# A change to a kernel

A Trainium2 kernel in raw Bass. Each change is traced through the code before it is run; then its result is given, and at the end why.

## The inputs

The reference program's inputs, by name, type and shape:

~~~text
L0_attn_hidden_states: float32 [1, 1024, 512]
L0_attn_Wq: float32 [4096, 512]
L0_attn_bq: float32 [4096]
L0_attn_Wk: float32 [1024, 512]
L0_attn_bk: float32 [1024]
L0_attn_Wv: float32 [1024, 512]
L0_attn_bv: float32 [1024]
L0_attn_Wo: float32 [512, 4096]
L0_attn_M: float32 [8, 128, 128]
L0_attn_z: float32 [8, 128]
L0_ffn_ln_w: float32 [512]
L0_ffn_gate_w: float32 [1792, 512]
L0_ffn_up_w: float32 [1792, 512]
L0_ffn_down_w: float32 [512, 1792]
L1_attn_Wqkv: float32 [512, 544]
L1_attn_Wo: float32 [512, 512]
L1_ffn_base_W: float32 [512, 512]
L1_ffn_gate_W: float32 [28, 512]
L1_ffn_lora_A: float32 [28, 8, 512]
L1_ffn_lora_B: float32 [28, 512, 8]
~~~

## The kernel

This version passes the check below. Parts that the changes do not touch are left out, as marked.

~~~python
from contextlib import ExitStack
import numpy as np
import concourse.bass as bass
from concourse import mybir
F32 = mybir.dt.float32
F32R = mybir.dt.float32r
BF16 = mybir.dt.bfloat16
U32 = mybir.dt.uint32
ALU = mybir.AluOpType
ACT = mybir.ActivationFunctionType
X = mybir.AxisListType.X
P = 128
S = 1024
HID = 512
NT = S // P
KC = HID // P
BANK = 512
LN_EPS = 1e-5
H0, D0, G0 = 8, 128, 4
DEN_EPS = 1e-6
INNER = 1792
NJ = INNER // P
RMS_EPS = 1e-5
HALF = 4
WCH = 2 * KC * P + HID
GW, UW, DW = 0, KC * P, 2 * KC * P
RAW_BUFS = 3
WO_BUFS = 4
HEADS_AT = (0, 2, 5, 8)
WBUFS = 3
H1, D1 = 32, 16
PAIRS = H1 // 2
SCALE = float(D1) ** -0.5
STK = 64
BIAS_ROWS = 6
QHI, QLO = BIAS_ROWS, BIAS_ROWS + 2 * D1
VW = 32
S1_BUFS, S2_BUFS, P_BUFS = 3, 2, 12
LEAD, DELAY = 2, 3
EARLY_FROM = 3
NE, RANK, SCALING = 28, 8, 2.0
ER = NE * RANK
LG = NE + ER
PHASES = 4
def split12(v):
    v = np.asarray(v, np.float32)
    hi = ((v.view(np.uint32) + np.uint32(0x800)) & np.uint32(0xFFFFF000)).view(np.float32)
    return hi, (v - hi).astype(np.float32)
def constants():
    slopes = ((2.0 ** (-(2.0 ** -2.0))) ** np.arange(1, H1 + 1, dtype=np.float64)).astype(np.float32)
# ... lines 51 to 62 left out
    later = np.where(c[None, :] > c[:, None], np.float32(-1e30), np.float32(0))
    masks = np.stack([np.eye(P, dtype=np.float32), later, later.T])
    return {
        "c_ident": np.eye(P, dtype=np.float32),
        "c_masks": masks.transpose(1, 0, 2),
        "c_qbias": q_bias,
        "c_kbias": k_bias,
        "c_w0": w0,
        "c_iota": np.tile(np.arange(NE, dtype=np.float32), (P, 1)),
    }
def score_pieces(t):
    kw = (t + 1) * P
    out = []
    if kw <= BANK:
        n = BANK // kw
        for j in range(0, PAIRS, n):
            out += [(p, j, n, 0, kw, 0) for p in range(2)]
    else:
        rest = kw - BANK
        n = BANK // rest
# ... lines 83 to 86 left out
def row_maxima_order():
    order = []
    for t in range(NT):
        items = [(t, n) for n in range(len(score_pieces(t)))]
        if t == 1 or t >= 3:
            order += items[:DELAY] + [(t - 1, len(score_pieces(t - 1)))] + items[DELAY:]
        else:
            order += items
        if t in (1, NT - 1):
            order.append((t, len(items)))
    return order
def attention_slots():
# ... lines 99 to 106 left out
    left = [item for item in row_maxima_order() if item[0] >= 2]
    due = [left.index((t, len(score_pieces(t)))) + 1 if t >= 2 else 0 for t in range(NT)]
    done, credit = 0, 0.0
    for n in range(4 * (start[NT - 1] - LEAD)):
        even = max((due[t] - done) / (4 * (start[t] - LEAD) - n) for t in range(2, NT) if 4 * (start[t] - LEAD) > n)
        credit += even
        take = min(int(credit + 1e-6), len(left))
        credit -= take
        slots[n // 4][3][n % 4] = left[:take]
        left = left[take:]
        done += take
    for last in left:
        slots[start[NT - 1] - LEAD][3][0].append(last)
    enter, busy, at = [], set(), 0
    for t in range(NT):
        at = max(at, (t + 1) * (t + 2) - 1 + 2)
# ... lines 123 to 127 left out
        at = max(enter[t] + 8, start[NT - 1])
        while at in busy:
# ... lines 130 to 132 left out
    for t in range(NT):
        slots[(t + 1) * (t + 2) + 1][4][0].append((t, "copy"))
        if t < NT - 1:
# ... lines 136 to 138 left out
            steps3 = (("stats3", -1, 1), ("norm3", 0, 0), ("turn3", 0, 4), ("high3", 1, 1), ("low3", 1, 3))
        else:
            steps = (("turn0", 0, 4), ("norm0", 0, 4), ("turn1", 1, 4), ("norm1", 1, 4), ("turn2", 2, 4),
                     ("high", 2, 4), ("low", 2, 4), ("project0", 3, 4), ("project1", 3, 4), ("project2", 3, 4),
                     ("project3", 3, 4), ("stats", 3, 4), ("apply", 4, 0))
            steps3 = (("stats3", -2, 4), ("norm3", -1, 4), ("turn3", 0, 4), ("high3", 0, 4), ("low3", 0, 4))
        for step, after, place in steps:
            slots[enter[t] + after][4][place].append((t, step))
        for step, after, place in steps3:
# ... lines 148 to 150 left out
def build(nc, A, out):
    ctx = ExitStack()
    with ctx:
        def sb(name, shape, dt=F32):
            return ctx.enter_context(nc.sbuf_tensor(name, shape, dt))
        def sem(name):
            return ctx.enter_context(nc.semaphore(name))
        def sems(name, n):
            return [sem(f"{name}{i}") for i in range(n)]
# ... lines 160 to 165 left out
        ident = sb("ident", [P, P])
        masks = sb("masks", [P, 3, P], BF16)
        w0 = sb("w0", [P, NT, 2, PAIRS])
        kbias = sb("kbias", [P, NT, BIAS_ROWS])
# ... lines 170 to 187 left out
        kib = 1024
        b_at = nc.sbuf_base
        c_at = b_at + 32 * kib + 512
        room = 158 * kib + 512
        sb("arena", [P, room // 4])
        def at(name, start, kb, shape, dt=F32):
            size = int(np.prod(shape[1:])) * mybir.dt.size(dt)
            assert start + int(kb * kib) + size <= b_at + room, (name, start + kb * kib + size - b_at - room)
            return nc.alloc_sbuf_tensor_at(name, shape, dt, offset=start + int(kb * kib))
        mt_hi = at("mt_hi", b_at, 0, [P, KC, S], F32R)
        mt_lo = at("mt_lo", b_at, 16, [P, KC, S], F32R)
        we_hi = at("we_hi", b_at, 0, [P, KC, HID + LG], F32R)
        we_lo = at("we_lo", b_at, 12, [P, KC, HID + LG], F32R)
        lb_hi = at("lb_hi", b_at, 24, [ER // 2, 2, HID], F32R)
        lb_lo = at("lb_lo", b_at, 28, [ER // 2, 2, HID], F32R)
        wq_hi = at("wq_hi", c_at, 0, [P, KC, H0 * D0], F32R)
        wq_lo = at("wq_lo", c_at, 16, [P, KC, H0 * D0], F32R)
        wo0_raw = at("wo0_raw", b_at, 0, [P, WO_BUFS, G0, HID])
        m_raw = at("m_raw", c_at, 40, [P, H0, D0])
        m_hi = at("m_hi", c_at, 44, [P, H0, D0], F32R)
        m_lo = at("m_lo", c_at, 48, [P, H0, D0], F32R)
        wsum_hi = at("wsum_hi", c_at, 36, [P, 2, HID], F32R)
        wsum_lo = at("wsum_lo", c_at, 52, [P, 2, HID], F32R)
        bq_b = at("bq_b", c_at, 58, [P, H0 * D0])
        z_b = at("z_b", c_at, 62, [P, H0 * D0])
        q0 = at("q0", c_at, 66, [P, H0 * D0])
        e0 = at("e0", c_at, 70, [P, H0 * D0])
        sig = at("sig", c_at, 74, [P, 2, H0 * D0])
        prod = at("prod", c_at, 82, [P, H0 * D0])
        sigt_hi = at("sigt_hi", c_at, 86, [P, H0, P], F32R)
        sigt_lo = at("sigt_lo", c_at, 90, [P, H0, P], F32R)
        mw_hi = at("mw_hi", c_at, 94, [P, H0, HID], F32R)
        mw_lo = at("mw_lo", c_at, 110, [P, H0, HID], F32R)
        wq_raw = at("wq_raw", c_at, 110, [P, KC, H0 * D0])
        mask_raw = at("mask_raw", c_at, 94, [P, 3, P])
        wf_hi = at("wf_hi", c_at, 0, [P, WBUFS, WCH], F32R)
        wf_lo = at("wf_lo", c_at, 18, [P, WBUFS, WCH], F32R)
        wf_raw = at("wf_raw", c_at, 36, [P, RAW_BUFS, WCH])
        silu = at("silu", c_at, 58, [P, 2, HALF * P])
        hid = at("hid", c_at, 62, [P, 2, HALF * P])
        hid_hi = at("hid_hi", c_at, 66, [P, 2, HALF * P], F32R)
        hid_lo = at("hid_lo", c_at, 70, [P, 2, HALF * P], F32R)
        wkv_raw = at("wkv_raw", c_at, 80, [P, KC, HID + 2 * D1])
        wkv_hi = at("wkv_hi", c_at, 89, [P, KC, HID + 2 * D1], F32R)
# ... lines 232 to 250 left out
        psum = ctx.enter_context(nc.psum_tensor("psum", [P, 8, BANK], F32))
        TR = [psum[:, b, :] for b in (6, 7, 6, 4)]
        Q0, SIGT, Y0 = psum[:, 0:2, :], psum[:, 2:4, :], [psum[:, 4, :], psum[:, 5, :]]
        GATE, UP, Y1 = psum[:, 0, :], psum[:, 1, :], psum[:, 2:6, :]
        QP, KVP, STKT = [psum[:, 0, :], psum[:, 1, :]], psum[:, 7, 0:2 * D1], [psum[:, 4, :], psum[:, 5, :]]
        S1 = [psum[:, b, :] for b in (2, 3, 7)]
        S2 = [psum[:, b, :] for b in range(4)]
        PV, BG = psum[:, 5:7, :], psum[:, 4, :]
        O3, L3 = [psum[:, b, :] for b in (0, 1, 5, 6)], [psum[:, 2, 0:LG], psum[:, 3, 0:LG]]
        HT = psum[:, 7, 0:2 * P]
        x_in = sems("x_in", NT)
        id_in, mask_in, bz_in, m_in, tab_in, lnw_in = map(sem, ("id_in", "mask_in", "bz_in", "m_in", "tab_in", "lnw_in"))
        wq_in = sems("wq_in", KC)
        wo0_in = sems("wo0_in", WO_BUFS)
        wf_in = sems("wf_in", RAW_BUFS)
        wkv_in, wo1_in, lb_in = sem("wkv_in"), sem("wo1_in"), sem("lb_in")
# ... lines 267 to 272 left out
        dve_step, act_step, pool_step = sem("dve_step"), sem("act_step"), sem("pool_step")
        mask_ready, mhalf_ready = sem("mask_ready"), sem("mhalf_ready")
        wq_hi_ready, wq_ready, m_hi_ready, m_ready = map(sem, ("wq_hi_ready", "wq_ready", "m_hi_ready", "m_ready"))
        wsum_hi_ready, mw_done, mw_hi_ready, mw_ready = map(
            sem, ("wsum_hi_ready", "mw_done", "mw_hi_ready", "mw_ready"))
        q0_done, q0_ready, q0_exp, q0_relu, sig_ready, prod_ready, den_ready, sig_scaled = map(
            sem, ("q0_done", "q0_ready", "q0_exp", "q0_relu", "sig_ready", "prod_ready", "den_ready", "sig_scaled"))
        sigt_done, sigt_hi_ready, sigt_ready = map(sem, ("sigt_done", "sigt_hi_ready", "sigt_ready"))
        wf_hi_ready, wf_ready, g_done, u_done, silu_ready, hid_f_ready, hid_hi_ready, hid_ready, down_done = map(
            sem, ("wf_hi_ready", "wf_ready", "g_done", "u_done", "silu_ready", "hid_f_ready", "hid_hi_ready",
                  "hid_ready", "down_done"))
        wsum_ready, wsum_lo_ready = sems("wsum_ready", 2), sems("wsum_lo_ready", 2)
        wkv_hi_ready, wkv_ready, wo1_hi_ready, wo1_ready = map(
            sem, ("wkv_hi_ready", "wkv_ready", "wo1_hi_ready", "wo1_ready"))
# ... lines 287 to 309 left out
        def s1_bank(use):
            return S1[use % (S1_BUFS if use >= s1_first else 2)]
        def s2_bank(use):
            return S2[use % (S2_BUFS if use < last_use else 4)]
        def cols(t):
            return slice(t * P, (t + 1) * P)
        def tile_transpose(p, t):
            if p in (1, 2):
                return mt_hi[:, :, cols(t)], mt_lo[:, :, cols(t)]
            if p == 3:
                return qt[:, 0:KC, cols(t)], qt[:, KC:2 * KC, cols(t)]
            return nt_hi[:, t % 2], nt_lo[:, t % 2]
        def delta_of(p, t):
            if p == 1 and t % HALF >= 2:
                return nx[:, 1, t % 2, :]
            return (delta3 if p == 3 else delta)[:, t % 2, :]
        def f32(ap):
            return ap.bitcast(F32)
        block = ctx.enter_context(nc.Block())
        @block.sync
        def _(sp):
# ... lines 331 to 336 left out
            sp.dma_start(z_b[:], A["z"].broadcast_to([P, H0 * D0])).then_inc(bz_in, 16)
            sp.dma_start(mask_raw[:], A["c_masks"]).then_inc(mask_in, 16)
            sp.dma_start(m_raw[:], A["m"]).then_inc(m_in, 16)
            sp.dma_start(lnw[:], A["lnw"].broadcast_to([P, HID])).then_inc(lnw_in, 16)
            for h in range(H0):
                if h < NT - 2:
                    sp.dma_start(x[:, h + 2, :], A["x"][0, (h + 2) * P:(h + 3) * P, :]).then_inc(x_in[h + 2], 16)
                if h >= WO_BUFS:
                    sp.wait_ge(wsum_lo_ready[h % 2], (h - WO_BUFS) // 2 + 1)
                sp.dma_start(wo0_raw[:, h % WO_BUFS], A["wo0"][h].rearrange("p (g n) -> p g n", g=G0))\
                  .then_inc(wo0_in[h % WO_BUFS], 16)
            sp.dma_start(kbias[:], A["c_kbias"]).then_inc(tab_in, 16)
            sp.dma_start(w0[:], A["c_w0"]).then_inc(tab_in, 16)
# ... lines 350 to 391 left out
        def _(dve):
            steps = [0]
            def link(ins):
                steps[0] += 1
                ins.then_inc(dve_step, 1)
                dve.wait_ge(dve_step, steps[0])
            def stats(kind, i, src, ready):
                link(dve.bn_stats(bn[:, kind, i, :], src))
                link(dve.bn_aggr(mv[:, kind, i, :], bn[:, kind, i, :]))
                v = mv[:, kind, i, 1:2]
                if kind == 0 and i // NT == 1:
                    ins = dve.tensor_scalar(ve[:, kind, i:i + 1], v, 1.0 + RMS_EPS, LN_EPS * RMS_EPS, ALU.mult, ALU.add)
                else:
                    ins = dve.tensor_scalar(ve[:, kind, i:i + 1], v, LN_EPS, None, ALU.add)
                ins.then_inc(ready, 1)
            def pre_stats(p, t):
                if p == 0:
                    dve.wait_ge(x_in[t], 16)
                else:
                    dve.wait_ge(x_ready[p - 1], t + 1)
                stats(0, p * NT + t, x[:, t, :], pre_var[p])
            def pre_norm(p, t):
                i = p * NT + t
                dve.wait_ge(pre_rstd[p], t + 1)
                if t >= 2:
                    dve.wait_ge(tr_done[p], t - 1)
                dve.tensor_scalar(nx[:, int(p == 1), t % 2, :], x[:, t, :], mv[:, 0, i, 0:1], rstd[:, 0, i:i + 1],
                                  ALU.subtract, ALU.mult).then_inc(nx_unscaled if p == 1 else nx_ready[p], 1)
            def pre_lo(p, t):
                hi, lo = tile_transpose(p, t)
                dve.wait_ge(nt_hi_ready[p], t + 1)
                dve.tensor_tensor(lo, TR[p].rearrange("p (k n) -> p k n", k=KC), f32(hi), ALU.subtract)\
                   .then_inc(nt_ready[p], 1)
            def post_stats(p, t, y):
                dve.wait_ge(y_done[p], t + 1)
                stats(1, p * NT + t, y, post_var[p])
            def wq_low(k):
                dve.wait_ge(wq_hi_ready, k + 1)
                dve.tensor_tensor(wq_lo[:, k, :], wq_raw[:, k, :], f32(wq_hi[:, k, :]), ALU.subtract)\
                   .then_inc(wq_ready, 1)
            def wo_sum(h):
                dve.wait_ge(wo0_in[h % WO_BUFS], 16 * (h // WO_BUFS + 1))
                w = wo0_raw[:, h % WO_BUFS]
                link(dve.tensor_tensor(w[:, 0:2], w[:, 0:2], w[:, 2:4], ALU.add))
                dve.tensor_tensor(w[:, 0], w[:, 0], w[:, 1], ALU.add).then_inc(wsum_ready[0], 1)
            def wo_low(h):
                dve.wait_ge(wsum_hi_ready, h + 1)
                if h >= 2:
                    dve.wait_ge(mw_done, h - 1)
                dve.tensor_tensor(wsum_lo[:, h % 2], wo0_raw[:, h % WO_BUFS, 0], f32(wsum_hi[:, h % 2]), ALU.subtract)\
                   .then_inc(wsum_lo_ready[0], 1)
            def mw_low(h):
                dve.wait_ge(mw_hi_ready, h + 1)
                dve.tensor_tensor(mw_lo[:, h, :], Y0[h % 2], f32(mw_hi[:, h, :]), ALU.subtract).then_inc(mw_ready, 1)
            def q_bias(t):
                dve.wait_ge(q0_done, t + 1)
                if t == 0:
                    dve.wait_ge(bz_in, 32)
                if t:
                    dve.wait_ge(q0_exp, t)
                    dve.wait_ge(q0_relu, t)
                dve.tensor_tensor(q0[:], Q0.rearrange("p a n -> p (a n)"), bq_b[:], ALU.add).then_inc(q0_ready, 1)
            def sigma(t):
                dve.wait_ge(q0_exp, t + 1)
                dve.wait_ge(q0_relu, t + 1)
                if t >= 2:
                    dve.wait_ge(sigt_done, t - 1)
                dve.scalar_tensor_tensor(sig[:, t % 2, :], e0[:], 1.0, q0[:], ALU.min, ALU.add).then_inc(sig_ready, 1)
            def denominator(t):
                dve.wait_ge(prod_ready, t + 1)
                link(dve.tensor_reduce(den[:, t, 0, :], prod[:].rearrange("p (h d) -> p h d", h=H0), X, ALU.add))
                link(dve.tensor_scalar(den[:, t, 1, :], den[:, t, 0, :], DEN_EPS, None, ALU.add))
                dve.reciprocal(den[:, t, 2, :], den[:, t, 1, :]).then_inc(den_ready, 1)
            def sig_low(t):
                dve.wait_ge(sigt_hi_ready, t + 1)
                dve.tensor_tensor(sigt_lo[:], SIGT.rearrange("p a (h n) -> p (a h) n", h=H0 // 2), f32(sigt_hi[:]),
                                  ALU.subtract).then_inc(sigt_ready, 1)
            def hidden(c):
                dve.wait_ge(silu_ready, c + 1)
                dve.wait_ge(u_done, c + 1)
                if c >= 2:
                    dve.wait_ge(hid_ready, c - 1)
                dve.tensor_tensor(hid[:, c % 2, :], silu[:, c % 2, :], UP, ALU.mult).then_inc(hid_f_ready, 1)
            def hidden_low(c):
                dve.wait_ge(hid_hi_ready, c + 1)
                dve.tensor_tensor(hid_lo[:, c % 2, :], hid[:, c % 2, :], f32(hid_hi[:, c % 2, :]), ALU.subtract)\
                   .then_inc(hid_ready, 1)
            pre_stats(0, 0)
            pre_norm(0, 0)
            pre_stats(0, 1)
            wq_low(0)
            pre_lo(0, 0)
            pre_norm(0, 1)
            for k in range(1, KC):
                wq_low(k)
            pre_lo(0, 1)
            for i in range(NT + 2):
                if i == NT + 1:
                    hidden(0)
                if 3 <= i:
                    pre_stats(1, i - 3)
                if i + 2 < NT:
                    pre_stats(0, i + 2)
                if 3 <= i:
                    pre_norm(1, i - 3)
                first, last = (HEADS_AT[i], HEADS_AT[i + 1]) if i < 3 else (0, 0)
                if i == 0:
                    wo_sum(0)
                    wo_low(0)
                if i == 1:
                    wo_low(2)
                    wo_sum(4)
                if i == 2:
                    wo_low(6)
                if i == 0:
                    dve.wait_ge(mask_in, 16)
                    dve.tensor_copy(masks[:], mask_raw[:]).then_inc(mask_ready, 1)
                if i < NT:
                    q_bias(i)
                if i + 2 < NT:
                    pre_norm(0, i + 2)
                if i < NT:
                    sigma(i)
                for h in range(first, last):
                    mw_low(h)
                    if h == 1:
                        wo_sum(2)
                    if h == 2:
                        wo_low(4)
                    if h == 3:
                        wo_sum(6)
                if 2 <= i:
                    post_stats(0, i - 2, Y0[i % 2])
                if 3 <= i:
                    pre_lo(1, i - 3)
                if i + 2 < NT:
                    pre_lo(0, i + 2)
                if 1 <= i <= NT:
                    sig_low(i - 1)
                if i < NT:
                    denominator(i)
            def y1(t):
                return Y1[:, t % HALF, :]
            hidden_low(0)
            for c in range(1, 2 * NJ):
                turned = c - NJ - 4
                hidden(c)
                if c == 1:
                    pre_stats(1, NT - 1)
                if 0 <= turned + 1 < HALF:
                    pre_norm(2, turned + 1)
                if 0 <= turned < HALF:
# ... lines 544 to 556 left out
            def q_low(t):
                dve.wait_ge(q_hi_ready, t + 1)
                s = qs[:, t % 2, :, :]
                dve.scalar_tensor_tensor(s[:, :, QLO:QLO + D1], QP[t % 2].rearrange("p (h d) -> p h d", d=D1), SCALE,
                                         f32(s[:, :, QHI:QHI + D1]), ALU.mult, ALU.subtract).then_inc(qs_ready, 1)
            def k_low(t):
                dve.wait_ge(k_hi_ready, t + 1)
                for r in range(2):
                    ins = dve.tensor_tensor(ks[:, t % 2, r, QHI + D1:QLO], KVP[:, 0:D1],
                                            f32(ks[:, t % 2, r, QHI:QHI + D1]), ALU.subtract)
                    ins.then_inc(ks_ready, 1)
            def q_turned(t, g):
                dve.wait_ge(qtr_done, 4 * t + g + 1)
                dve.tensor_copy(qt[:, 4 * g:4 * g + 4, cols(t)],
                                STKT[g % 2].rearrange("p (j n) -> p j n", j=4)).then_inc(qt_dve, 1)
            def row_maxima(t, n):
                b = t % 2
                use = s1_use[t, n]
                if n < len(pieces[t]):
# ... lines 576 to 586 left out
                    if (t + 1) * P > BANK:
                        link(dve.tensor_tensor(wshift[:, b, 0, :], rowmax[:, b, 0, :], rowmax[:, b, 1, :], ALU.max))
                        m = wshift[:, b, 0, :]
                    link(dve.tensor_tensor(wshift[:, b, 1, :], w0[:, t, :], m, ALU.subtract))
                    w = wshift[:, b, 1, :]
                    link(dve.tensor_copy(shift[:, b, :, 0, :].bitcast(F32R), w))
                    dve.tensor_tensor(shift[:, b, :, 1, :], w, shift[:, b, :, 0, :], ALU.subtract)\
                       .then_inc(shift_ready, 1)
                else:
                    dve.wait_ge(s1_done, use + 1)
                    if t >= 2:
# ... lines 598 to 616 left out
            def back(t, step):
# ... lines 618 to 626 left out
                elif step == "low":
                    dve.wait_ge(at_hi_ready, t + 1)
                    dve.tensor_tensor(at_lo, BG.rearrange("p (k n) -> p k n", k=KC), f32(at_hi), ALU.subtract)\
                       .then_inc(bg_a_read, 1)
                elif step == "stats":
# ... lines 632 to 638 left out
            def gates(t):
# ... lines 640 to 642 left out
                link(dve.max(top[:, t, :], l))
                dve.tensor_tensor(prob[:, t, 0:1], top[:, t, 1:2], top[:, t, 0:1], ALU.subtract).then_inc(gap_ready, 1)
                link(dve.max_index(topi[:, t, :], top[:, t, :], l))
                link(dve.tensor_copy(top[:, t, 0:2], topi[:, t, 0:2]))
# ... lines 647 to 661 left out
            def h_low(t):
                dve.wait_ge(ht_hi_ready, t + 1)
                dve.tensor_tensor(ht_lo[:, t % 2], HT[0:ER // 2, :].rearrange("p (c n) -> p c n", c=2),
                                  f32(ht_hi[:, t % 2]), ALU.subtract).then_inc(ht_ready, 1)
            def experts(e):
                i = e // 2
                if e % 2 == 0:
                    if i < NT:
                        gates(i)
                else:
                    if 3 <= i:
                        post_stats(3, i - 3, O3[(i - 3) % 4])
                    if 1 <= i <= NT:
                        h_low(i - 1)
# ... lines 676 to 686 left out
        def _(act):
            def split_hi(dst, src, sem_, scale=1.0):
                act.activation(dst, src, ACT.Copy, scale=scale).then_inc(sem_, 1)
            def pre_hi(p, t):
                hi, _ = tile_transpose(p, t)
                act.wait_ge(tr_done[p], t + 1)
                if p == 0 and t >= 2:
                    act.wait_ge(q0_done, t - 1)
                split_hi(hi, TR[p].rearrange("p (k n) -> p k n", k=KC), nt_hi_ready[p])
            def post_apply(p, t, y):
                i = p * NT + t
                act.wait_ge(post_rstd[p], t + 1)
                if p == 1:
                    if t >= HALF:
                        act.wait_ge(x_ready[p], t - HALF + 1)
                elif t >= 2:
                    act.wait_ge(x_ready[p], t - 1)
                act.activation(delta_of(p, t), y, ACT.Identity, bias=mv[:, 1, i, 0:1],
                               scale=rstd[:, 1, i:i + 1]).then_inc(delta_ready[p], 1)
            act.wait_ge(wq_in[0], 16)
            split_hi(wq_hi[:, 0, :], wq_raw[:, 0, :], wq_hi_ready)
            pre_hi(0, 0)
            for k in range(1, KC):
                act.wait_ge(wq_in[k], 16)
                split_hi(wq_hi[:, k, :], wq_raw[:, k, :], wq_hi_ready)
            pre_hi(0, 1)
            act.wait_ge(m_in, 16)
            split_hi(m_hi[:], m_raw[:], m_hi_ready)
            def sig_high(t):
                act.wait_ge(sigt_done, t + 1)
                if t:
                    act.wait_ge(y_done[0], t)
                split_hi(sigt_hi[:], SIGT.rearrange("p a (h n) -> p (a h) n", h=H0 // 2), sigt_hi_ready)
            def weight_hi(c):
                act.wait_ge(wf_in[c % RAW_BUFS], 16 * (c // RAW_BUFS + 1))
                if c >= WBUFS:
                    act.wait_ge(down_done, c - WBUFS + 1)
                elif c == 0:
                    act.wait_ge(q0_done, NT)
                split_hi(wf_hi[:, c % WBUFS, :], wf_raw[:, c % RAW_BUFS, :], wf_hi_ready)
            def gate_silu(c):
                act.wait_ge(g_done, c + 1)
                if c >= 2:
                    act.wait_ge(hid_f_ready, c - 1)
                act.activation(silu[:, c % 2, :], GATE, ACT.Silu).then_inc(silu_ready, 1)
            for i in range(NT + 2):
                if 1 <= i <= NT:
                    act.wait_ge(den_ready, i)
                    for h in range(H0):
                        w = slice(h * D0, (h + 1) * D0)
                        s = sig[:, (i - 1) % 2, w]
                        ins = act.activation(s, s, ACT.Copy, scale=den[:, i - 1, 2, h:h + 1])
                    ins.then_inc(sig_scaled, 1)
                first, last = (HEADS_AT[i], HEADS_AT[i + 1]) if i < 3 else (0, 0)
                def wsum_high(h):
                    act.wait_ge(wsum_ready[h % 2], h // 2 + 1)
                    if h >= 2:
                        act.wait_ge(mw_done, h - 1)
                    split_hi(wsum_hi[:, h % 2], wo0_raw[:, h % WO_BUFS, 0], wsum_hi_ready)
                for h in range(first, min(first + 2, last)):
                    wsum_high(h)
                if i < NT:
                    act.wait_ge(q0_ready, i + 1)
                    if i:
                        act.wait_ge(sig_ready, i)
                    act.activation(e0[:], q0[:], ACT.Exp).then_inc(q0_exp, 1)
                    act.activation(q0[:], q0[:], ACT.Relu).then_inc(q0_relu, 1)
                for h in range(first, last):
                    act.wait_ge(mw_done, h + 1)
                    split_hi(mw_hi[:, h, :], Y0[h % 2], mw_hi_ready)
                    if h + 2 < last:
                        wsum_high(h + 2)
                if i == NT - 1:
                    weight_hi(0)
                if i == NT + 1:
                    gate_silu(0)
                if 3 <= i:
                    pre_hi(1, i - 3)
                if i + 2 < NT:
                    pre_hi(0, i + 2)
                if 1 <= i <= NT:
                    sig_high(i - 1)
                if 2 <= i:
                    post_apply(0, i - 2, Y0[i % 2])
                if i == NT:
                    weight_hi(1)
            for c in range(2 * NJ):
                if c:
                    gate_silu(c)
                if c + 2 < 2 * NJ:
                    weight_hi(c + 2)
                if 0 <= c - NJ - 4 < HALF:
                    pre_hi(2, c - NJ - 4)
                act.wait_ge(hid_f_ready, c + 1)
                if c >= 2:
                    act.wait_ge(down_done, c - 1)
                split_hi(hid_hi[:, c % 2, :], hid[:, c % 2, :], hid_hi_ready)
                if c == 3:
                    pre_hi(1, NT - 1)
                if 8 <= c < 8 + KC:
                    act.wait_ge(wkv_in, 16)
                    split_hi(wkv_hi[:, c - 8], wkv_raw[:, c - 8], wkv_hi_ready)
                if c == NJ:
                    for t in range(HALF):
# ... lines 791 to 825 left out
            def back(t, step):
# ... lines 827 to 831 left out
                elif step == "high":
                    act.wait_ge(bg_a, t + 1)
                    if t:
                        act.wait_ge(y_done[2], t)
                    split_hi(at_hi, BG.rearrange("p (k n) -> p k n", k=KC), at_hi_ready)
                elif step == "apply":
                    post_apply(2, t, BG)
                elif step == "high3":
                    pre_hi(3, t)
            def experts(e):
                i = e // 2
                if e % 2 == 0:
                    if i < NT:
                        act.wait_ge(gap_ready, i + 1)
                        act.activation(prob[:, i, 1:2], prob[:, i, 0:1], ACT.Exp).then_inc(gap_exp, 1)
                else:
                    if 1 <= i <= NT:
                        t = i - 1
                        act.wait_ge(ht_done, t + 1)
                        if t >= 2:
                            act.wait_ge(y_done[3], t - 1)
                        split_hi(ht_hi[:, t % 2], HT[0:ER // 2, :].rearrange("p (c n) -> p c n", c=2), ht_hi_ready)
                    if 3 <= i:
                        post_apply(3, i - 3, O3[(i - 3) % 4])
# ... lines 856 to 872 left out
        def _(pool):
            steps = [0]
            def link(ins):
                steps[0] += 1
                ins.then_inc(pool_step, 1)
                pool.wait_ge(pool_step, steps[0])
            def power(dst, src):
                return pool.tensor_tensor(dst, src, mhalf[:], ALU.pow)
            def pre_scale(p, t):
                i = p * NT + t
                pool.wait_ge(pre_var[p], t + 1)
                power(rstd[:, 0, i:i + 1], ve[:, 0, i:i + 1]).then_inc(pre_rstd[p], 1)
            def weigh(t):
                if t == 0:
                    pool.wait_ge(lnw_in, 16)
                pool.wait_ge(nx_unscaled, t + 1)
                n = nx[:, 1, t % 2, :]
                pool.tensor_tensor(n, n, lnw[:], ALU.mult).then_inc(nx_ready[1], 1)
            def post_scale(p, t):
                i = p * NT + t
                pool.wait_ge(post_var[p], t + 1)
                link(power(rstd[:, 1, i:i + 1], ve[:, 1, i:i + 1]))
                m = mv[:, 1, i, 0:1]
                pool.tensor_scalar(m, m, rstd[:, 1, i:i + 1], -1.0, ALU.mult, ALU.mult).then_inc(post_rstd[p], 1)
            def add(p, t):
                pool.wait_ge(delta_ready[p], t + 1)
                pool.tensor_tensor(x[:, t, :], x[:, t, :], delta_of(p, t), ALU.add).then_inc(x_ready[p], 1)
            link(pool.memset(mhalf[:], -0.5))
            link(pool.memset(vals[:], 0.0))
            pool.memset(vals[:, :, D1:D1 + 1], 1.0).then_inc(pads_ready, 1)
            pre_scale(0, 0)
            pre_scale(0, 1)
            def weight_lo(c):
                pool.wait_ge(wf_hi_ready, c + 1)
                b, r = c % WBUFS, c % RAW_BUFS
                pool.tensor_tensor(wf_lo[:, b, :], wf_raw[:, r, :], f32(wf_hi[:, b, :]), ALU.subtract)\
                    .then_inc(wf_ready, 1)
            def wo_sum(h):
                pool.wait_ge(wo0_in[h % WO_BUFS], 16 * (h // WO_BUFS + 1))
                w = wo0_raw[:, h % WO_BUFS]
                link(pool.tensor_tensor(w[:, 0:2], w[:, 0:2], w[:, 2:4], ALU.add))
                pool.tensor_tensor(w[:, 0], w[:, 0], w[:, 1], ALU.add).then_inc(wsum_ready[1], 1)
            def wo_low(h):
                pool.wait_ge(wsum_hi_ready, h + 1)
                if h >= 2:
                    pool.wait_ge(mw_done, h - 1)
                pool.tensor_tensor(wsum_lo[:, 1], wo0_raw[:, h % WO_BUFS, 0], f32(wsum_hi[:, 1]), ALU.subtract)\
                    .then_inc(wsum_lo_ready[1], 1)
            pool.wait_ge(m_hi_ready, 1)
            pool.tensor_tensor(m_lo[:], m_raw[:], f32(m_hi[:]), ALU.subtract).then_inc(m_ready, 1)
            for i in range(NT + 2):
                if 3 <= i:
                    pre_scale(1, i - 3)
                if i + 2 < NT:
                    pre_scale(0, i + 2)
                if 3 <= i:
                    weigh(i - 3)
                if i == 0:
                    wo_sum(1)
                    wo_low(1)
                if i == 1:
                    wo_low(3)
                    wo_sum(5)
                if i == 2:
                    wo_low(5)
                    wo_sum(7)
                if i < NT:
                    pool.wait_ge(sig_ready, i + 1)
                    if i:
                        pool.wait_ge(den_ready, i)
                    pool.tensor_tensor(prod[:], sig[:, i % 2, :], z_b[:], ALU.mult).then_inc(prod_ready, 1)
                if i == 0:
                    wo_sum(3)
                if i == 2:
                    wo_low(7)
                if 2 <= i:
                    post_scale(0, i - 2)
                    add(0, i - 2)
                if NT - 1 <= i <= NT:
                    weight_lo(i - NT + 1)
            for c in range(2 * NJ):
                if c >= 2:
                    weight_lo(c)
                if c == 3:
                    pre_scale(1, NT - 1)
                if c == 4:
                    weigh(NT - 1)
                if c == NJ + 1:
                    for t in range(HALF):
                        post_scale(1, t)
                if 0 <= c - NJ - 2 < HALF:
                    add(1, c - NJ - 2)
                if 9 <= c < 9 + KC:
                    k = c - 9
                    pool.wait_ge(wkv_hi_ready, k + 1)
                    pool.tensor_tensor(wkv_lo[:, k], wkv_raw[:, k], f32(wkv_hi[:, k]), ALU.subtract)\
                        .then_inc(wkv_ready, 1)
                if c == 9 + KC:
# ... lines 971 to 999 left out
            pool.wait_ge(wo1_hi_ready, 1)
            pool.tensor_tensor(wo1_lo[:], wo1_raw[:], f32(wo1_hi[:]), ALU.subtract).then_inc(wo1_ready, 1)
            def expert_weights(k):
                pool.wait_ge(we_in[k % 2], 16 * (k // 2 + 1))
                pool.tensor_copy(we_hi[:, k, :], we_raw[:, k % 2, :]).then_inc(we_hi_ready, 1)
                pool.wait_ge(we_hi_ready, k + 1)
                pool.tensor_tensor(we_lo[:, k, :], we_raw[:, k % 2, :], f32(we_hi[:, k, :]), ALU.subtract)\
                    .then_inc(we_ready, 1)
            def adapter_weights(c):
                pool.wait_ge(lb_in, 16 * (c + 1))
                pool.tensor_copy(lb_hi[:, c, :], lb_raw[:]).then_inc(lb_hi_ready, 1)
                pool.wait_ge(lb_hi_ready, c + 1)
                pool.tensor_tensor(lb_lo[:, c, :], lb_raw[:], f32(lb_hi[:, c, :]), ALU.subtract).then_inc(lb_ready, 1)
            for t, kb, p, after, steps_back, e in slots:
                for g in range(5):
# ... lines 1015 to 1029 left out
        def _(pe):
            def product(dst, hi, lo, w_hi, w_lo, first, last):
                pe.matmul(dst, hi, w_hi, start=first, stop=False, skip_group_check=True)
                pe.matmul(dst, hi, w_lo, start=False, stop=False, skip_group_check=True)
                return pe.matmul(dst, lo, w_hi, start=False, stop=last, skip_group_check=True)
            def turn(dst, src):
                return pe.transpose(dst, src, ident[:])
            def pre_turn(p, t):
                pe.wait_ge(nx_ready[p], t + 1)
                if t:
                    pe.wait_ge(nt_ready[p], t)
                for k in range(KC):
                    ins = turn(TR[p][:, k * P:(k + 1) * P], nx[:, int(p == 1), t % 2, k * P:(k + 1) * P])
                ins.then_inc(tr_done[p], 1)
            def gate_up(c, part):
# ... lines 1045 to 1050 left out
                if c:
                    pe.wait_ge(free, c)
                else:
                    pe.wait_ge(q0_ready, NT)
                for k in range(KC):
# ... lines 1056 to 1062 left out
            pre_turn(0, 1)
            for i in range(NT + 2):
                if i < NT:
                    pe.wait_ge(nt_ready[0], i + 1)
                    if i:
                        pe.wait_ge(q0_ready, i)
                    for n in range(2):
                        for k in range(KC):
                            if i == 0 and n == 0:
                                pe.wait_ge(wq_ready, k + 1)
                            w = slice(n * HID, (n + 1) * HID)
                            ins = product(Q0[:, n, :], nt_hi[:, i % 2, k], nt_lo[:, i % 2, k],
                                          wq_hi[:, k, w], wq_lo[:, k, w], k == 0, k == KC - 1)
                    ins.then_inc(q0_done, 1)
                if i < 3:
                    if i == 0:
                        pe.wait_ge(m_ready, 1)
                    for h in range(HEADS_AT[i], HEADS_AT[i + 1]):
                        pe.wait_ge(wsum_lo_ready[h % 2], h // 2 + 1)
                        if h >= 2:
                            pe.wait_ge(mw_ready, h - 1)
                        product(Y0[h % 2], m_hi[:, h], m_lo[:, h], wsum_hi[:, h % 2], wsum_lo[:, h % 2], True, True)\
                            .then_inc(mw_done, 1)
                if 2 <= i:
                    t = i - 2
                    pe.wait_ge(sigt_ready, t + 1)
                    if t == 0:
                        pe.wait_ge(mw_ready, H0)
                    if t >= 2:
                        pe.wait_ge(delta_ready[0], t - 1)
                    for h in range(H0):
                        ins = product(Y0[t % 2], sigt_hi[:, h], sigt_lo[:, h], mw_hi[:, h], mw_lo[:, h],
                                      h == 0, h == H0 - 1)
                    ins.then_inc(y_done[0], 1)
                if 3 <= i:
                    pre_turn(1, i - 3)
                if i + 2 < NT:
                    pre_turn(0, i + 2)
                if 1 <= i <= NT:
                    t = i - 1
                    pe.wait_ge(sig_scaled, t + 1)
                    if t:
                        pe.wait_ge(sigt_ready, t)
# ... lines 1106 to 1111 left out
            def down(c):
# ... lines 1113 to 1115 left out
                for m in range(HALF):
                    if c == NJ:
                        pe.wait_ge(delta_ready[1], m + 1)
                    ins = product(Y1[:, m, :], hid_hi[:, c % 2, m * P:(m + 1) * P], hid_lo[:, c % 2, m * P:(m + 1) * P],
                                  wf_hi[:, b, w], wf_lo[:, b, w], j == 0, j == NJ - 1)
                    if j == NJ - 1:
                        ins.then_inc(y_done[1], 1)
                if j < NJ - 1:
                    ins.then_inc(down_done, 1)
                else:
                    pe.wait_ge(y_done[1], HALF * (c // NJ + 1))
                    pe.sem_inc(down_done, 1)
# ... lines 1128 to 1140 left out
            def s1_item(t, n):
# ... lines 1142 to 1156 left out
                for i in range(nh):
                    ins = pe.matmul(dst[:, i * kw:(i + 1) * kw], qt[:, j + i, cols(t)], kt[:, q, k0:k0 + kw],
                                    start=(i == 0), stop=not diagonal, skip_group_check=True)
                if diagonal:
                    ins = pe.matmul(dst[:, 0:nh * kw].rearrange("p (h k) -> p h k", h=nh)[:, :, kw - P:kw],
                                    masks[:, 0, :], masks[:, 1, :].unsqueeze(1).broadcast_to([P, nh, P]),
                                    start=False, stop=True, skip_group_check=True)
                ins.then_inc(s1_done, 1)
            def project(t, k, dst, w):
                return product(dst, mt_hi[:, k, cols(t)], mt_lo[:, k, cols(t)], wkv_hi[:, k, w], wkv_lo[:, k, w],
                               k == 0, k == KC - 1)
            def turn_keys(u):
                pe.wait_ge(nt_ready[2], min(NT, max(HALF, u + HALF - 1)))
                if u:
                    pe.wait_ge(kt_ready, 2 * u)
                pe.wait_ge(qs_bias, 2 * (u + 1))
                pe.wait_ge(ks_ready, 2 * (u + 1))
                turn(TR[2][:, 0:P], f32(ks[:, u % 2].rearrange("p r c -> p (r c)"))).then_inc(ktr_done, 1)
            def turn_queries(u, g):
                if g == 0:
                    pe.wait_ge(qs_ready, u + 1)
                    if u == 0:
                        pe.wait_ge(delta_ready[1], NT)
                    else:
                        pe.wait_ge(qt_act, 2 * u)
                if g == 1 and u:
# ... lines 1183 to 1192 left out
            def early_items(t, place):
                items = early[t][place]
                if items:
                    pe.wait_ge(mask_ready, 1)
                    pe.wait_ge(delta_ready[1], NT)
                    pe.wait_ge(qt_act, 2 * (items[-1][0] + 1))
                    pe.wait_ge(qt_dve, 2 * (items[-1][0] + 1))
                for item in items:
                    s1_item(*item)
# ... lines 1202 to 1254 left out
            def values(batch, t, kb, p):
                pe.wait_ge(p_ready, 4 * batch + 4)
                if kb == 0 and p == 0 and t:
                    pe.wait_ge(o_read, t)
                for g in range(4):
                    ins = pe.matmul(PV[VW * g:VW * (g + 1), p, :], vals[:, kb, :],
                                    probs[:, (4 * batch + g) % P_BUFS, :], start=(kb == 0), stop=(kb == t),
                                    skip_group_check=True)
                ins.then_inc(pv_done, 1)
# ... lines 1264 to 1351 left out
    def hidden_major(w):
        return w.T.reshape(KC, P, w.shape[0]).transpose(1, 0, 2)
# ... lines 1354 to 1372 left out
def kernel(**inputs):
# ... lines 1374 to 1377 left out
    for name, a in {**layouts({n: np.asarray(v) for n, v in inputs.items()}), **constants()}.items():
        a = np.ascontiguousarray(a)
        arrays[f"in_{name}"] = a
        aps[name] = nc.dram_tensor(f"in_{name}", a.shape, mybir.dt.from_np(a.dtype), kind="ExternalInput").ap()
    out = nc.dram_tensor("out_0", (1, S, HID), F32, kind="ExternalOutput").ap()
# ... lines 1383 to 1386 left out
~~~

## The check

Each version is built for the chip and then run in the instruction-level simulator with its race detector on. The run must end, and the outputs must be finite and agree with the reference within bounds. A version can fail by a data race, a semaphore race, a deadlock, NaN or inf, wrong values, a read of memory that it has not written, or a refusal by the build. The simulator fills memory that was never written with NaN and refuses most reads of bytes that still belong to an earlier tile.

## Change 1, to the kernel above

~~~diff
--- before.py
+++ after.py
@@ -26,6 +26,7 @@
 GW, UW, DW = 0, KC * P, 2 * KC * P
 RAW_BUFS = 3
 WO_BUFS = 4
+WSUM_BUFS = 3
 HEADS_AT = (0, 2, 5, 8)
 WBUFS = 3
 H1, D1 = 32, 16
@@ -206,8 +207,8 @@
         m_raw = at("m_raw", c_at, 40, [P, H0, D0])
         m_hi = at("m_hi", c_at, 44, [P, H0, D0], F32R)
         m_lo = at("m_lo", c_at, 48, [P, H0, D0], F32R)
-        wsum_hi = at("wsum_hi", c_at, 36, [P, 2, HID], F32R)
-        wsum_lo = at("wsum_lo", c_at, 52, [P, 2, HID], F32R)
+        wsum_hi = at("wsum_hi", c_at, 32, [P, WSUM_BUFS, HID], F32R)
+        wsum_lo = at("wsum_lo", c_at, 52, [P, WSUM_BUFS, HID], F32R)
         bq_b = at("bq_b", c_at, 58, [P, H0 * D0])
         z_b = at("z_b", c_at, 62, [P, H0 * D0])
         q0 = at("q0", c_at, 66, [P, H0 * D0])
@@ -436,9 +437,9 @@
                 dve.tensor_tensor(w[:, 0], w[:, 0], w[:, 1], ALU.add).then_inc(wsum_ready[0], 1)
             def wo_low(h):
                 dve.wait_ge(wsum_hi_ready, h + 1)
-                if h >= 2:
-                    dve.wait_ge(mw_done, h - 1)
-                dve.tensor_tensor(wsum_lo[:, h % 2], wo0_raw[:, h % WO_BUFS, 0], f32(wsum_hi[:, h % 2]), ALU.subtract)\
+                if h >= WSUM_BUFS:
+                    dve.wait_ge(mw_done, h - WSUM_BUFS + 1)
+                dve.tensor_tensor(wsum_lo[:, h % WSUM_BUFS], wo0_raw[:, h % WO_BUFS, 0], f32(wsum_hi[:, h % WSUM_BUFS]), ALU.subtract)\
                    .then_inc(wsum_lo_ready[0], 1)
             def mw_low(h):
                 dve.wait_ge(mw_hi_ready, h + 1)
@@ -497,29 +498,29 @@
                 first, last = (HEADS_AT[i], HEADS_AT[i + 1]) if i < 3 else (0, 0)
                 if i == 0:
                     wo_sum(0)
+                    dve.wait_ge(mask_in, 16)
+                    dve.tensor_copy(masks[:], mask_raw[:]).then_inc(mask_ready, 1)
                     wo_low(0)
                 if i == 1:
+                    wo_sum(4)
                     wo_low(2)
-                    wo_sum(4)
+                    wo_low(4)
                 if i == 2:
                     wo_low(6)
-                if i == 0:
-                    dve.wait_ge(mask_in, 16)
-                    dve.tensor_copy(masks[:], mask_raw[:]).then_inc(mask_ready, 1)
                 if i < NT:
                     q_bias(i)
+                for h in range(first, min(first + 2, last)):
+                    mw_low(h)
                 if i + 2 < NT:
                     pre_norm(0, i + 2)
                 if i < NT:
                     sigma(i)
-                for h in range(first, last):
+                for h in range(first + 2, last):
                     mw_low(h)
-                    if h == 1:
-                        wo_sum(2)
-                    if h == 2:
-                        wo_low(4)
-                    if h == 3:
-                        wo_sum(6)
+                if i == 0:
+                    wo_sum(2)
+                if i == 1:
+                    wo_sum(6)
                 if 2 <= i:
                     post_stats(0, i - 2, Y0[i % 2])
                 if 3 <= i:
@@ -730,6 +731,12 @@
                     act.wait_ge(hid_f_ready, c - 1)
                 act.activation(silu[:, c % 2, :], GATE, ACT.Silu).then_inc(silu_ready, 1)
             for i in range(NT + 2):
+                first, last = (HEADS_AT[i], HEADS_AT[i + 1]) if i < 3 else (0, 0)
+                for h in range(first, last):
+                    act.wait_ge(wsum_ready[h % 2], h // 2 + 1)
+                    if h >= WSUM_BUFS:
+                        act.wait_ge(mw_done, h - WSUM_BUFS + 1)
+                    split_hi(wsum_hi[:, h % WSUM_BUFS], wo0_raw[:, h % WO_BUFS, 0], wsum_hi_ready)
                 if 1 <= i <= NT:
                     act.wait_ge(den_ready, i)
                     for h in range(H0):
@@ -737,25 +744,19 @@
                         s = sig[:, (i - 1) % 2, w]
                         ins = act.activation(s, s, ACT.Copy, scale=den[:, i - 1, 2, h:h + 1])
                     ins.then_inc(sig_scaled, 1)
-                first, last = (HEADS_AT[i], HEADS_AT[i + 1]) if i < 3 else (0, 0)
-                def wsum_high(h):
-                    act.wait_ge(wsum_ready[h % 2], h // 2 + 1)
-                    if h >= 2:
-                        act.wait_ge(mw_done, h - 1)
-                    split_hi(wsum_hi[:, h % 2], wo0_raw[:, h % WO_BUFS, 0], wsum_hi_ready)
+                def mw_high(h):
+                    act.wait_ge(mw_done, h + 1)
+                    split_hi(mw_hi[:, h, :], Y0[h % 2], mw_hi_ready)
                 for h in range(first, min(first + 2, last)):
-                    wsum_high(h)
+                    mw_high(h)
                 if i < NT:
                     act.wait_ge(q0_ready, i + 1)
                     if i:
                         act.wait_ge(sig_ready, i)
                     act.activation(e0[:], q0[:], ACT.Exp).then_inc(q0_exp, 1)
                     act.activation(q0[:], q0[:], ACT.Relu).then_inc(q0_relu, 1)
-                for h in range(first, last):
-                    act.wait_ge(mw_done, h + 1)
-                    split_hi(mw_hi[:, h, :], Y0[h % 2], mw_hi_ready)
-                    if h + 2 < last:
-                        wsum_high(h + 2)
+                for h in range(first + 2, last):
+                    mw_high(h)
                 if i == NT - 1:
                     weight_hi(0)
                 if i == NT + 1:
@@ -914,9 +915,9 @@
                 pool.tensor_tensor(w[:, 0], w[:, 0], w[:, 1], ALU.add).then_inc(wsum_ready[1], 1)
             def wo_low(h):
                 pool.wait_ge(wsum_hi_ready, h + 1)
-                if h >= 2:
-                    pool.wait_ge(mw_done, h - 1)
-                pool.tensor_tensor(wsum_lo[:, 1], wo0_raw[:, h % WO_BUFS, 0], f32(wsum_hi[:, 1]), ALU.subtract)\
+                if h >= WSUM_BUFS:
+                    pool.wait_ge(mw_done, h - WSUM_BUFS + 1)
+                pool.tensor_tensor(wsum_lo[:, h % WSUM_BUFS], wo0_raw[:, h % WO_BUFS, 0], f32(wsum_hi[:, h % WSUM_BUFS]), ALU.subtract)\
                     .then_inc(wsum_lo_ready[1], 1)
             pool.wait_ge(m_hi_ready, 1)
             pool.tensor_tensor(m_lo[:], m_raw[:], f32(m_hi[:]), ALU.subtract).then_inc(m_ready, 1)
@@ -934,8 +935,9 @@
                     wo_low(3)
                     wo_sum(5)
                 if i == 2:
+                    wo_sum(7)
                     wo_low(5)
-                    wo_sum(7)
+                    wo_low(7)
                 if i < NT:
                     pool.wait_ge(sig_ready, i + 1)
                     if i:
@@ -943,8 +945,6 @@
                     pool.tensor_tensor(prod[:], sig[:, i % 2, :], z_b[:], ALU.mult).then_inc(prod_ready, 1)
                 if i == 0:
                     wo_sum(3)
-                if i == 2:
-                    wo_low(7)
                 if 2 <= i:
                     post_scale(0, i - 2)
                     add(0, i - 2)
@@ -1081,7 +1081,7 @@
                         pe.wait_ge(wsum_lo_ready[h % 2], h // 2 + 1)
                         if h >= 2:
                             pe.wait_ge(mw_ready, h - 1)
-                        product(Y0[h % 2], m_hi[:, h], m_lo[:, h], wsum_hi[:, h % 2], wsum_lo[:, h % 2], True, True)\
+                        product(Y0[h % 2], m_hi[:, h], m_lo[:, h], wsum_hi[:, h % WSUM_BUFS], wsum_lo[:, h % WSUM_BUFS], True, True)\
                             .then_inc(mw_done, 1)
                 if 2 <= i:
                     t = i - 2
~~~

### Trace

1. Hunks in order.
 - Constant `WSUM_BUFS = 3`.
 - `wsum_hi` moves from `c_at` 36 to 32 KiB. It and `wsum_lo` (52) grow from 2 to 3 slots of 2 KiB.
 - DVE `wo_low`: slot `h % WSUM_BUFS`, guard `mw_done >= h - 2` from h = 3.
 - DVE loop: the mask copy goes before `wo_low(0)`; `wo_sum(4)` before `wo_low(2)`, `wo_low(4)`; the first two `mw_low` of a group go before `pre_norm`/`sigma`; `wo_sum(2)`, `wo_sum(6)` follow the `mw_low` calls.
 - ACT: all `wsum_hi` splits of a group go to the top of the iteration; two `mw_high` go before the Exp.
 - Pool: `wo_low` slot and guard; `wo_sum(7)`, `wo_low(5)`, `wo_low(7)` in a row at i = 2.
 - PE: slot index only.

2. Space. `wq_lo` is 4·1024·4 = 16 KiB at 16, ending at 32. `wsum_hi` is now 32..38, and `m_raw` begins at 40. `wsum_lo` is 52..58, and `bq_b` begins at 58; `m_lo` ends at 52. No printed early buffer is hit. Lines 232 to 250 are left out, so buffers placed there are not judged.

3. Later tenants of those bytes. `wf_lo` is 18..36 in three 6 KiB slots, so slot 2 (30..36) now covers `wsum_hi` slots 0 and 1. Can `weight_lo(2)` write them while PE still reads? It waits `wf_hi_ready >= 3`. ACT makes that increment after `act.wait_ge(mw_done, h + 1)` for h = 7, so every product has finished. The third `wf_hi` split follows `weight_hi(0)`, which also waits `q0_done` 8. Closed.

4. `wf_raw` is 36..54: slot 0 = 36..42, slot 1 = 42..48, slot 2 = 48..54. It covers `wsum_hi` slot 2 (last use h = 5) and `wsum_lo` slot 0 (last use h = 6). The sync waits for `wf_in` are left out. In the old layout raw slot 0 covered the old `wsum_hi` slot of h = 7, and raw slots 1 and 2 cover `m_hi` and `m_lo`, which product 7 still reads. A guard sufficient for those also covers earlier products; the printed lines cannot show the guard itself.

5. Slot reuse. Slots for h = 0..7 are 0,1,2,0,1,2,0,1. For h = 3, `mw_done >= 1` means product 0 is done. For h = 4 it is 2, for h = 5 it is 3, for h = 6 it is 4, and for h = 7 it is 5, each the previous tenant's product. Low writers alternate: slot 0 is DVE, Pool, DVE, and each change of writer passes through that PE wait. `wo_low(h)` reads the high slot before `wsum_lo_ready` lets product h run, so the slot cannot be recycled under it. Both ACT and the low engines carry the guard. Closed.

6. Raw reuse. SP reloads slot `h % 4` only after `wsum_lo_ready[h % 2] >= (h-4)//2+1`: h = 4 needs low 0, h = 5 low 1, h = 6 low 2, h = 7 low 3. Each parity is incremented by one engine in the order 0,2,4,6 or 1,3,5,7. ACT's raw read precedes the low read through `wsum_hi_ready`. Each `wo0_in` wait is passed before its slot can be reloaded.

7. Mask. `mask_raw` is 94..95.5 KiB, inside `mw_hi[:, 0]` (94..96). ACT formerly wrote `mw_hi` head 0 only after `q0_ready`; now `mw_high(0)` runs before that wait. Is the mask copy still ahead? The copy now precedes `wo_low(0)` on DVE, and that increments `wsum_lo_ready[0]`; PE waits for it, then `mw_done` 1 releases ACT. The Trainium skill's PSUM page states that the VectorE queue is strict FIFO, and its VectorE page says the next op starts after the pipe empties, except that one that is not held starts earlier, though the automatic DRAIN after each op is no data-visibility fence for a read after write. Here the hazard is a read followed by a later engine's write, so reads consumed before `wo_low(0)` completes are enough. Closed by the move itself.

8. `mw_lo` is 110..126 over `wq_raw`. `mw_low(0)` runs after all `wq_low` on DVE, and the `link` wait in `wo_sum(0)`, which stands between them, covers those reads. ACT's reads of `wq_raw` ended by `wq_hi_ready`, which `wq_low` waits for. Closed.

9. Deadlock, i = 0. ACT splits 0 and 1 on `wsum_ready` 1 and 1. DVE does `wo_sum(0)`, mask, `wo_low(0)`; Pool does `wo_sum(1)`, `wo_low(1)`. PE finishes Q0(0), then products 0 and 1 with `m_ready` already given by Pool's prologue. ACT does `mw_high(0)`, `mw_high(1)`, then waits `q0_ready` 1. DVE issues `q_bias(0)` before `mw_low(0)`, so no circle. Exp, Relu, `sigma(0)`, Pool's `prod`, then `wo_sum(2)` and `wo_sum(3)` follow.

10. i = 1. ACT needs `wsum_ready[0]` 2 and `[1]` 2, both from i = 0, and `[0]` 3 from `wo_sum(4)`, which DVE now does before `wo_low(2)`. That sum needs the reload after low 0. `wo_low(4)` needs `wsum_hi_ready` 5 and `mw_done` 2; both come without later DVE work. Pool's `wo_low(3)` needs high 4. PE: product 2 waits `mw_ready` 1, product 3 waits 2, product 4 waits 3. DVE reaches `mw_low(2)` after `q_bias(1)`, whose `q0_done` 2 PE issues before the products. ACT passes `den_ready` 1 (DVE at i = 0), `mw_high(2)`, `mw_high(3)`, Exp(1), then `mw_high(4)`; DVE matches with `mw_low(2)`, `mw_low(3)`, `sigma(1)`, `mw_low(4)`.

11. i = 2. High 5 uses Pool's `wo_sum(5)`, high 6 DVE's `wo_sum(6)`, high 7 Pool's `wo_sum(7)`, placed before `wo_low(5)`. Guards 3, 4, 5 on `mw_done` were all met at i = 1. Raw 3 needs `wo_low(3)`, done. Products 5, 6, 7 wait `mw_ready` 4, 5, 6; the last comes from `mw_low(5)`, after `q_bias(2)`. `sigma(2)` needs `sigt_done` 1, given by PE at i = 1. Then `mw_low(7)` yields `mw_ready` 8 for Y0(0), before `post_stats(0, 0)`. No circle; for i >= 3 the group is empty.

12. PSUM. Product h writes bank 4 or 5 only after `mw_ready >= h - 1`, meaning low h−2 has been read, and ACT's read of that bank precedes the low. While DVE reads one bank ACT may read the other. Q0 stays in banks 0 and 1, `SIGT` in 2 and 3, the `pre_turn` transposes in 6 and 7. No same-bank pair is left unordered.

13. Weighing. Slots, raw reuse, waits and banks close on the printed lines. The riskiest new access is ACT's early write of `mw_hi[:, 0]` over `mask_raw`, closed by the copy standing before `wo_low(0)` and its `wsum_lo_ready` chain. The remaining doubt is the unseen DMA guard of `wf_raw` and unseen buffers. The forecast is a pass.

Verdict before the run: it passes the check (chance of passing: 90 in 100).

### Result

The version passed the check.

## Why change 1 passed

A near version failed with a data race:

~~~text
RaceCondition: Single-core race (core 0)
WRITE(mw_hi_71) without proper synchronization with prior op READ(mask_raw_74) which is DVE instruction #21, but this WRITE is only synchronized with DVE instructions through #20.
Prior Instruction I-308 : DVE TensorCopy wait:S[mask_in]>=16 out=[dt.bfloat16@masks_set:[[384, 128], [1, 384]]] in=[dt.float32@mask_raw_74_set:[[384, 128], [1, 384]]]  update:S[mask_ready]++1
Current Instruction I-2257 : ACT Activation wait:S[mw_done]>=1 out=[dt.float32r@mw_hi_71_set:[[4096, 128], [1, 512]]] in=[dt.float32@psum_set+2048:[[4096, 128], [1, 512]], 0, 1, 0] func=ActivationFunctionType.Copy  update:S[mw_hi_ready]++1
~~~

From that version to this one:

~~~diff
--- before.py
+++ after.py
@@ -499,4 +499,6 @@
                 if i == 0:
                     wo_sum(0)
+                    dve.wait_ge(mask_in, 16)
+                    dve.tensor_copy(masks[:], mask_raw[:]).then_inc(mask_ready, 1)
                     wo_low(0)
                 if i == 1:
@@ -506,7 +508,4 @@
                 if i == 2:
                     wo_low(6)
-                if i == 0:
-                    dve.wait_ge(mask_in, 16)
-                    dve.tensor_copy(masks[:], mask_raw[:]).then_inc(mask_ready, 1)
                 if i < NT:
                     q_bias(i)
~~~

The tightest place is the aliasing of `mask_raw`, 94 to 95.5 KiB above `c_at`, with `mw_hi[:, 0]`, 94 to 96. The change lets ACT's first `mw_high` run before its `q0_ready` wait. In the kernel before the change that wait protected the copy, because `q_bias(0)` stood after `dve.tensor_copy(masks[:], mask_raw[:])` on DVE.

Now the copy stands before `wo_low(0)`, whose `.then_inc(wsum_lo_ready[0], 1)` releases PE's product 0, whose `mw_done` releases `act.wait_ge(mw_done, h + 1)`. ACT's write therefore follows a DVE instruction later than the copy.

In the near version the copy stood after `wo_low(0)`. The message names I-308, the copy, as DVE #21, and I-2257, ACT's write on `S[mw_done]>=1`, as synchronized only through #20, likely `wo_low(0)`. Nothing held #21 ahead of the write. Hunk 1 inserts the copy before `wo_low(0)`; hunk 2 removes the late one.

The deciding rule comes from the message: a wait credits DVE instructions up to the one that signalled. The Trainium skill's strict FIFO for VectorE agrees with that order. The slot guards also hold: `mw_done >= h - 2` from h = 3 is the previous tenant's product. A run on a chip is not run.

The trace in hindsight. The forecast was right. Step 7 decided it: it found the `mask_raw` overlap, saw that the `q0_ready` protection was gone and closed the case with the copy placed before `wo_low(0)`. The near version's message confirms this exact pair. Recounted: slots 0,1,2,0,1,2,0,1, guards 1 to 5 for h = 3 to 7, and the KiB ranges. Steps 2 and 4 left open unseen buffers and the sync waits for `wf_in`; the pass settles them for the simulator only. Step 4 leaned on an unseen guard being sufficient.

To carry over. When a write is moved ahead of a wait in a kernel that reuses addresses, list every buffer sharing its bytes and check that each last read stands before the instruction whose increment starts the remaining wait chain.
